# First version of a two-direction WKV mixer fused with a quantised-GELU FFN: fp16 weight rings with hi/lo activation splitting, hand-placed semaphores in hardware loops, and a run-time-selected fp32 path

A Trainium2 kernel in raw Bass, reviewed for correctness before it was run.

## The reference

~~~python
import numpy as np
import jax
import jax.numpy as jnp
def _softmax(x, axis=-1):
    return jax.nn.softmax(x, axis=axis)
def _gelu(x):
    return jax.nn.gelu(x, approximate=True)
def _silu(x):
    return jax.nn.silu(x)
def _sigmoid(x):
    return jax.nn.sigmoid(x)
def _layernorm(x, axis=-1, eps=1e-05):
    m = jnp.mean(x, axis=axis, keepdims=True)
    v = jnp.var(x, axis=axis, keepdims=True)
    return (x - m) / jnp.sqrt(v + eps)
def _scatter_add(tgt, idx, src, axis=0):
    return tgt.at[idx].add(src)
def _segment_sum(src, seg, n):
    return jax.ops.segment_sum(src, seg, n)
kernel_name = 'mk_adaln_ffn_d1_seqx_r2_f14d94'
def setup_inputs(seed: int=0):
    np.random.seed(seed)
    _w = jnp.asarray
    def _rec_inputs():
        import jax
        import jax.numpy as jnp
        _rk = jax.random.key(seed)
        x = -0.000125 + 0.9999 * jax.random.normal(jax.random.fold_in(_rk, 1), (4, 1024, 1024), jnp.float32)
        _lenS = 1024 - jax.random.randint(jax.random.fold_in(_rk, 7), (4,), 0, max(1, 1024 // 4) + 1, jnp.int32)
        _lenS2 = 1024 - jax.random.randint(jax.random.fold_in(_rk, 8), (4,), 0, max(1, 1024 // 4) + 1, jnp.int32)
        fside_BxSxS_0 = -1.52775e-05 + 0.999936 * jax.random.normal(jax.random.fold_in(_rk, 11), (4, 1024, 1024), jnp.float32)
        cond_512 = -5.03954e-05 + 1.00559 * jax.random.normal(jax.random.fold_in(_rk, 12), (4, 256), jnp.float32)
        return (x, fside_BxSxS_0, cond_512)
    x, fside_BxSxS_0, cond_512 = _rec_inputs()
    def _L0_cond_setup():
        import jax, jax.numpy as jnp
        from jax import lax
        import numpy as np
        B, T, C, TD = (8, 1024, 1024, 256)
        def _bi_wkv(r, k, v, w, u, time_emb):
            tf = jax.nn.sigmoid(jnp.sum(time_emb, axis=-1))[:, None, None]
            decay = jnp.exp(-jnp.exp(w.astype(jnp.float32)))[None, :] * (0.5 + 0.5 * tf[:, :, 0])
            kf = k.astype(jnp.float32)
            vf = v.astype(jnp.float32)
            ek = jnp.exp(jnp.minimum(kf, 30.0))
            ekv = ek * vf
            def step(carry, x):
                a, b = carry
                ekv_t, ek_t = x
                a = a * decay + ekv_t
                b = b * decay + ek_t
                return ((a, b), (a, b))
            ekv_t = jnp.swapaxes(ekv, 0, 1)
            ek_t = jnp.swapaxes(ek, 0, 1)
            init = (jnp.zeros_like(decay), jnp.zeros_like(decay))
            _, (nf, df) = lax.scan(step, init, (ekv_t, ek_t))
            _, (nb, db) = lax.scan(step, init, (ekv_t, ek_t), reverse=True)
            nf = jnp.swapaxes(nf, 0, 1)
            df = jnp.swapaxes(df, 0, 1)
            nb = jnp.swapaxes(nb, 0, 1)
            db = jnp.swapaxes(db, 0, 1)
            euk = jnp.exp(jnp.minimum(u.astype(jnp.float32)[None, None, :] + kf, 30.0))
            num = nf + nb - ekv + euk * vf
            den = df + db - ek + euk
            base = jax.nn.sigmoid(r.astype(jnp.float32)) * (num / jnp.maximum(den, 1e-08))
            out = base * (0.8 + 0.2 * tf)
            return out.astype(r.dtype)
        key = jax.random.key(seed)
        ks = jax.random.split(key, 6)
        return {'r': jax.random.normal(ks[0], (B, T, C), dtype=jnp.float32), 'k': jax.random.normal(ks[1], (B, T, C), dtype=jnp.float32), 'v': jax.random.normal(ks[2], (B, T, C), dtype=jnp.float32), 'w': jax.random.normal(ks[3], (C,), dtype=jnp.float32), 'u': jax.random.normal(ks[4], (C,), dtype=jnp.float32), 'time_emb': jax.random.normal(ks[5], (B, TD), dtype=jnp.float32)}
    _L0_cond_all = _L0_cond_setup()
    _L0_cond_in = {k: v for k, v in _L0_cond_all.items() if k in ('w', 'u')}
    del _L0_cond_all
    def _L0_ffn_setup():
        import jax, jax.numpy as jnp
        import numpy as np
        D_MODEL = 1024
        D_FF = 4096
        BATCH = 4
        SEQ = 1024
        MAX_EXP = 4
        NUM_BITS = 8
        C_CHUNKS = 2
        SCALE = 0.1
        def _pow2_ternary(key, out_dim, in_dim, max_exp):
            k1, k2 = jax.random.split(key)
            t = jax.random.randint(k1, (out_dim, in_dim), -1, 2).astype(jnp.float32)
            e = jax.random.randint(k2, (out_dim, in_dim), 0, max_exp + 1).astype(jnp.float32)
            return t * jnp.exp2(-e)
        def _lookup_act(h):
            total_bits = NUM_BITS * C_CHUNKS
            qmax = 2 ** (total_bits - 1) - 1
            qmin = -2 ** (total_bits - 1)
            q = jnp.clip(jnp.round(h / SCALE), qmin, qmax)
            return jax.nn.gelu(q * SCALE)
        key = jax.random.key(seed)
        kx, k1, k2 = jax.random.split(key, 3)
        x = jax.random.normal(kx, (BATCH, SEQ, D_MODEL), dtype=jnp.float32)
        W1 = _pow2_ternary(k1, D_FF, D_MODEL, MAX_EXP)
        W2 = _pow2_ternary(k2, D_MODEL, D_FF, MAX_EXP)
        return {'x': x, 'W1': W1, 'W2': W2}
    _L0_ffn_all = _L0_ffn_setup()
    _L0_ffn_in = {k: v for k, v in _L0_ffn_all.items() if k in ('W1', 'W2')}
    del _L0_ffn_all
    return {'x': x, 'fside_BxSxS_0': fside_BxSxS_0, 'cond_512': cond_512, 'L0_cond_w': _L0_cond_in['w'], 'L0_cond_u': _L0_cond_in['u'], 'L0_ffn_W1': _L0_ffn_in['W1'], 'L0_ffn_W2': _L0_ffn_in['W2']}
def reference(x, fside_BxSxS_0, cond_512, L0_cond_w, L0_cond_u, L0_ffn_W1, L0_ffn_W2):
    import jax
    import jax.numpy as jnp
    def _L0_cond_ref(r, k, v, w, u, time_emb):
        import jax, jax.numpy as jnp
        from jax import lax
        import numpy as np
        B, T, C, TD = (8, 1024, 1024, 256)
        def _bi_wkv(r, k, v, w, u, time_emb):
            tf = jax.nn.sigmoid(jnp.sum(time_emb, axis=-1))[:, None, None]
            decay = jnp.exp(-jnp.exp(w.astype(jnp.float32)))[None, :] * (0.5 + 0.5 * tf[:, :, 0])
            kf = k.astype(jnp.float32)
            vf = v.astype(jnp.float32)
            ek = jnp.exp(jnp.minimum(kf, 30.0))
            ekv = ek * vf
            def step(carry, x):
                a, b = carry
                ekv_t, ek_t = x
                a = a * decay + ekv_t
                b = b * decay + ek_t
                return ((a, b), (a, b))
            ekv_t = jnp.swapaxes(ekv, 0, 1)
            ek_t = jnp.swapaxes(ek, 0, 1)
            init = (jnp.zeros_like(decay), jnp.zeros_like(decay))
            _, (nf, df) = lax.scan(step, init, (ekv_t, ek_t))
            _, (nb, db) = lax.scan(step, init, (ekv_t, ek_t), reverse=True)
            nf = jnp.swapaxes(nf, 0, 1)
            df = jnp.swapaxes(df, 0, 1)
            nb = jnp.swapaxes(nb, 0, 1)
            db = jnp.swapaxes(db, 0, 1)
            euk = jnp.exp(jnp.minimum(u.astype(jnp.float32)[None, None, :] + kf, 30.0))
            num = nf + nb - ekv + euk * vf
            den = df + db - ek + euk
            base = jax.nn.sigmoid(r.astype(jnp.float32)) * (num / jnp.maximum(den, 1e-08))
            out = base * (0.8 + 0.2 * tf)
            return out.astype(r.dtype)
        return _bi_wkv(r, k, v, w, u, time_emb)
    def _L0_ffn_ref(x, W1, W2):
        import jax, jax.numpy as jnp
        import numpy as np
        D_MODEL = 1024
        D_FF = 4096
        BATCH = 4
        SEQ = 1024
        MAX_EXP = 4
        NUM_BITS = 8
        C_CHUNKS = 2
        SCALE = 0.1
        def _pow2_ternary(key, out_dim, in_dim, max_exp):
            k1, k2 = jax.random.split(key)
            t = jax.random.randint(k1, (out_dim, in_dim), -1, 2).astype(jnp.float32)
            e = jax.random.randint(k2, (out_dim, in_dim), 0, max_exp + 1).astype(jnp.float32)
            return t * jnp.exp2(-e)
        def _lookup_act(h):
            total_bits = NUM_BITS * C_CHUNKS
            qmax = 2 ** (total_bits - 1) - 1
            qmin = -2 ** (total_bits - 1)
            q = jnp.clip(jnp.round(h / SCALE), qmin, qmax)
            return jax.nn.gelu(q * SCALE)
        h = jnp.einsum('bsd,fd->bsf', x, W1)
        a = _lookup_act(h)
        return jnp.einsum('bsf,df->bsd', a, W2)
    x = x + _L0_ffn_ref(_L0_cond_ref(x, fside_BxSxS_0, fside_BxSxS_0, L0_cond_w, L0_cond_u, cond_512), L0_ffn_W1, L0_ffn_W2)
    return x
_drawn_inputs = setup_inputs
def setup_inputs(seed=0):
    import zlib
    import numpy as np
    out = dict(_drawn_inputs(seed))
    spreads = {}
    factors = {}
    for name, (base, spread) in spreads.items():
        noise = np.random.default_rng([zlib.crc32(name.encode()), seed]).standard_normal(out[name].shape)
        drawn = base * np.exp(spread * noise) if base else spread * noise
        out[name] = jnp.asarray(drawn.astype(out[name].dtype))
    for name, factor in factors.items():
        out[name] = (out[name] * factor).astype(out[name].dtype)
    return out
~~~

## The kernel

A first version; none has passed the check yet.

The kernel computes the bidirectional WKV gate one half-sequence at a time with prefix scans, and overlaps each half's scans with the FFN matmuls of the half before it. Weights are cast once to fp16 in DRAM and streamed through small rings. Activations are split into an fp16 high part and an fp16 remainder, so two fp16 matmuls give nearly fp32 accuracy. While it runs, the kernel compares every fp16 weight with its fp32 original and bounds the size of v. If either test fails, a flag sends every engine but GpSimd through a plain fp32 version that rewrites the output.

~~~python
from contextlib import ExitStack
import concourse.bass as bass
from concourse import mybir
P = 128
ALU = mybir.AluOpType
ACT = mybir.ActivationFunctionType
F16 = mybir.dt.float16
F32 = mybir.dt.float32
I16 = mybir.dt.int16
I32 = mybir.dt.int32
AX_X = mybir.AxisListType.X
CLIP = 30.0
EXP_CLIP = 10686474581524.463
DEN_MIN = 1e-8
QSTEP = 0.1
OUT_SCALE = 64.0
ACT_SCALE = 16.0
V_LIMIT = 1000.0
def adaln_ffn_kernel(nc, x, fside, cond, w, u, w1, w2, out):
    B, HALVES, CT, _, T = x.shape
    TD = cond.shape[1]
    STEPS = w1.shape[0]
    DT = w2.shape[0]
    FT = w2.shape[2]
    FPS = FT // STEPS
    BLOCKS = B * HALVES
    ITER = STEPS // 2
    CHUNK = FPS * CT * P
    PIECE = CHUNK // ITER
    assert DT == STEPS == CT and HALVES == 2 and FPS == 4 and CHUNK == FT * P
    with ExitStack() as ctx:
        def sb(name, shape, dt):
            return ctx.enter_context(nc.sbuf_tensor(name, shape, dt))
        def sem(name):
            return ctx.enter_context(nc.semaphore(name))
        w1_half = nc.dram_tensor("w1_half", [STEPS, P, CHUNK], F16).ap()
        w2_half = nc.dram_tensor("w2_half", [DT, P, CHUNK], F16).ap()
        w1_full = w1.rearrange("s p j c m -> s p (j c m)")
        w2_full = w2.rearrange("s p f m -> s p (f m)")
        w_ring = sb("w_ring", [P, 4, CHUNK], F16)
        act = sb("act", [P, FT, 2, T], F16)
        mix = sb("mix", [P, 2, CT, 2, T], F16)
        w1_ring = w_ring[:, 0:2, :].rearrange("p s (j c m) -> p s j c m", j=FPS, c=CT)
        w2_ring = w_ring[:, 2:4, :].rearrange("p s (f m) -> p s f m", f=FT)
        w_gen = w_ring[:, :, :].bitcast(F32).rearrange("p (s a) n -> p s (a n)", s=2)
        w1_gen = w_gen.rearrange("p s (j c m) -> p s j c m", j=FPS, c=CT)
        w2_gen = w_gen.rearrange("p s (f m) -> p s f m", f=FT)
        act_gen = act[:, :, :, :].bitcast(F32).rearrange("p f a t -> p f (a t)")
        mix_gen = mix[:, :, :, :, :].bitcast(F32).rearrange("p s c a t -> p s c (a t)")
        V = sb("V", [P, T], F32)
        R = sb("R", [P, T], F32)
        EK = sb("EK", [P, T], F32)
        BON = sb("BON", [P, T], F32)
        EKV = sb("EKV", [P, T], F32)
        NUM = sb("NUM", [P, T], F32)
        DEN = sb("DEN", [P, T], F32)
        VP = sb("VP", [P, T], F32)
        EKP = sb("EKP", [P, T], F32)
        EKVP = sb("EKVP", [P, T], F32)
        carry = sb("carry", [P, 2, CT], F32)
        q16 = sb("q16", [P, 2, T], I16)
        a32 = sb("a32", [P, 4, T], F32)
        xy = sb("xy", [P, 2, T], F32)
        chk_full = sb("chk_full", [P, PIECE], F32)
        chk_half = sb("chk_half", [P, PIECE], F16)
        w_sb = sb("w_sb", [P, CT], F32)
        u_sb = sb("u_sb", [P, CT], F32)
        cond_sb = sb("cond_sb", [P, B, TD], F32)
        tsum = sb("tsum", [P, B], F32)
        tf = sb("tf", [P, B], F32)
        dfac = sb("dfac", [P, B], F32)
        ogain = sb("ogain", [P, B], F32)
        ogain_gen = sb("ogain_gen", [P, B], F32)
        decay = sb("decay", [P, B, CT], F32)
        bad = sb("bad", [P, BLOCKS * 2 * ITER], F32)
        vsum = sb("vsum", [P, BLOCKS * CT], F32)
        verdict = sb("verdict", [P, 4], F32)
        ones = sb("ones", [P, 1], F32)
        flag = sb("flag", [1, 1], I32)
        h_ps = [ctx.enter_context(nc.psum_tensor(f"h_ps{j}", [P, T], F32)) for j in range(FPS)]
        y_ps = [ctx.enter_context(nc.psum_tensor(f"y_ps{j}", [P, T], F32)) for j in range(2)]
        f_ps = ctx.enter_context(nc.psum_tensor("f_ps", [P, 1], F32))
        s_const = sem("s_const")
        s_setup = sem("s_setup")
        s_w1cast = sem("s_w1cast")
        s_w2cast = sem("s_w2cast")
        s_v = sem("s_v")
        s_r = sem("s_r")
        s_vp = sem("s_vp")
        s_exps = sem("s_exps")
        s_expp = sem("s_expp")
        s_tanh = sem("s_tanh")
        s_ekp = sem("s_ekp")
        s_ekvp = sem("s_ekvp")
        s_denp = sem("s_denp")
        s_nump = sem("s_nump")
        s_ek = sem("s_ek")
        s_ekv = sem("s_ekv")
        s_bon = sem("s_bon")
        s_vchk = sem("s_vchk")
        s_vbon = sem("s_vbon")
        s_nfwd = sem("s_nfwd")
        s_dfwd = sem("s_dfwd")
        s_nbwd = sem("s_nbwd")
        s_dbwd = sem("s_dbwd")
        s_carry = sem("s_carry")
        s_num1 = sem("s_num1")
        s_den1 = sem("s_den1")
        s_num2 = sem("s_num2")
        s_den2 = sem("s_den2")
        s_den3 = sem("s_den3")
        s_rcp = sem("s_rcp")
        s_gate = sem("s_gate")
        s_out = sem("s_out")
        s_mixhi = sem("s_mixhi")
        s_mix = sem("s_mix")
        s_w1 = [sem(f"s_w1_{k}") for k in range(2)]
        s_w2 = [sem(f"s_w2_{k}") for k in range(2)]
        s_wgen = [sem(f"s_wgen_{k}") for k in range(2)]
        s_h = sem("s_h")
        s_q = [sem(f"s_q{j}") for j in range(FPS)]
        s_gelu = [sem(f"s_gelu{j}") for j in range(FPS)]
        s_ahi = [sem(f"s_ahi{j}") for j in range(FPS)]
        s_alo = [sem(f"s_alo{j}") for j in range(FPS)]
        s_y = sem("s_y")
        s_x = [sem(f"s_x{k}") for k in range(2)]
        s_res = [sem(f"s_res{k}") for k in range(2)]
        s_store = [sem(f"s_store{k}") for k in range(2)]
        s_chkload = sem("s_chkload")
        s_chk = sem("s_chk")
        s_vote = sem("s_vote")
        s_votes = sem("s_votes")
        s_flag = sem("s_flag")
        block = ctx.enter_context(nc.Block())
        def each_block(eng, do_block, first):
            with eng.Fori(0, B - 1) as b:
                do_block(first + 2 * b, b, b, 0)
                do_block(first + 2 * b + 1, b, b + 1, 1)
            do_block(first + BLOCKS - 2, B - 1, B - 1, 0)
            do_block(first + BLOCKS - 1, B - 1, None, 1)
        @block.sync
        def _(sp):
            sp.dma_start(w_sb[:], w).then_inc(s_const, 16)
            sp.dma_start(u_sb[:], u).then_inc(s_const, 16)
            sp.dma_start(cond_sb[:, :, :].rearrange("p b t -> p (b t)"),
                         cond.rearrange("(o b) t -> o (b t)", o=1).to_broadcast([P, B * TD])).then_inc(s_const, 16)
            def load_tile(g, pg, b, late, c):
                if late:
                    sp.wait_ge(s_ekvp, pg)
                    sp.dma_start(VP[:, :], fside[b, 0, c]).then_inc(s_vp, 16)
                v_from, r_from = fside[b, int(late), c], x[b, int(late), c]
                sp.wait_ge(s_gate, g)
                sp.dma_start(R[:, :], r_from).then_inc(s_r, 16)
                sp.dma_start(V[:, :], v_from).then_inc(s_v, 16)
            def load_check(n, phase, i):
                full, half = ((w1_full, w1_half), (w2_full, w2_half))[phase]
                sp.wait_ge(s_chk, 2 * ITER * n + ITER * phase + i)
                sp.dma_start(chk_full[:, :], full[n].rearrange("p (i m) -> i p m", i=ITER)[i]).then_inc(s_chkload, 16)
                sp.dma_start(chk_half[:, :], half[n].rearrange("p (i m) -> i p m", i=ITER)[i]).then_inc(s_chkload, 16)
            for c in range(CT):
                load_tile(c, c, 0, True, c)
            sp.wait_ge(s_w1cast, 16 * STEPS)
            for k in range(2):
                sp.dma_start(w_ring[:, k, :], w1_half[k]).then_inc(s_w1[k], 16)
            sp.wait_ge(s_w2cast, 16 * DT)
            for k in range(2):
                sp.dma_start(w_ring[:, 2 + k, :], w2_half[k]).then_inc(s_w2[k], 16)
            def residual(n, b, slot, i, k):
                sp.wait_ge(s_store[k], 16 * (ITER * n + i))
                sp.dma_start(xy[:, k, :], x[b, 1 - slot, 2 * i + k]).then_inc(s_x[k], 16)
            def store(n, b, slot, i, k):
                sp.wait_ge(s_res[k], ITER * n + i + 1)
                sp.dma_start(out[b, 1 - slot, 2 * i + k], xy[:, k, :]).then_inc(s_store[k], 16)
            def ffn_block(n, b, next_b, slot):
                for k in range(2):
                    residual(n, b, slot, 0, k)
                for i in range(ITER):
                    if next_b is not None:
                        load_tile(CT * (n + 1) + i, CT * next_b + i, next_b, slot == 1, i)
                    for k in range(2):
                        s = 2 * i + k
                        if not (next_b is None and i == ITER - 1):
                            sp.wait_ge(s_h, FT * n + FPS * (s + 1))
                            sp.dma_start(w_ring[:, k, :], w1_half[(s + 2) % STEPS]).then_inc(s_w1[k], 16)
                        if k == 0:
                            load_check(n, 0, i)
                for i in range(ITER):
                    if next_b is not None:
                        c = ITER + i
                        load_tile(CT * (n + 1) + c, CT * next_b + c, next_b, slot == 1, c)
                    for k in range(2):
                        d = 2 * i + k
                        if not (next_b is None and i == ITER - 1):
                            sp.wait_ge(s_y, DT * n + d + 1)
                            sp.dma_start(w_ring[:, 2 + k, :], w2_half[(d + 2) % DT]).then_inc(s_w2[k], 16)
                        if k == 0:
                            load_check(n, 1, i)
                        store(n, b, slot, i, k)
                        if i + 1 < ITER:
                            residual(n, b, slot, i + 1, k)
            each_block(sp, ffn_block, 0)
            for k in range(2):
                sp.wait_ge(s_store[k], 16 * ITER * BLOCKS)
            def general_block(n, b, next_b, slot):
                for c in range(CT):
                    load_tile(CT * n + c, CT * (B + b) + c, b, slot == 0, c)
                for k in range(2):
                    residual(n, b, slot, 0, k)
                for t in range(STEPS + DT):
                    k = t % 2
                    m = n - BLOCKS
                    if t < 2:
                        sp.wait_ge(s_y, DT * n)
                    elif t < STEPS + 2:
                        sp.wait_ge(s_h, FT * n + FPS * (t - 1))
                    else:
                        sp.wait_ge(s_y, DT * n + (t - STEPS - 1))
                    src = w1_full[t] if t < STEPS else w2_full[t - STEPS]
                    sp.dma_start(w_gen[:, k, :], src).then_inc(s_wgen[k], 16)
                    if t >= STEPS + 2:
                        d = t - STEPS - 2
                        store(n, b, slot, d // 2, k)
                        residual(n, b, slot, d // 2 + 1, k)
                for d in (DT - 2, DT - 1):
                    store(n, b, slot, d // 2, d % 2)
            sp.wait_ge(s_flag, 1)
            needs_general = sp.value_load(flag[0:1, 0:1], min_val=0, max_val=1)
            with sp.If(needs_general > 0):
                each_block(sp, general_block, BLOCKS)
                for k in range(2):
                    sp.wait_ge(s_store[k], 16 * ITER * 2 * BLOCKS)
        @block.gpsimd
        def _(pool):
            for c in range(STEPS):
                pool.dma_start(w1_half[c], w1_full[c]).then_inc(s_w1cast, 16)
            for d in range(DT):
                pool.dma_start(w2_half[d], w2_full[d]).then_inc(s_w2cast, 16)
            pool.wait_ge(s_w1cast, 16 * STEPS)
            pool.wait_ge(s_w2cast, 16 * DT)
        @block.tensor
        def _(pe):
            def hidden(n, i, weights, parts, loaded):
                pe.wait_ge(s_mix, CT * (n + 1))
                for k in range(2):
                    loaded(k)
                    for j in range(FPS):
                        pe.wait_ge(s_q[j], STEPS * n + 2 * i + k)
                        for c in range(CT):
                            for p, rhs in enumerate(parts(c)):
                                mm = pe.matmul(h_ps[j][:, :], weights[:, k, j, c, :], rhs,
                                               start=(c == 0 and p == 0),
                                               stop=(c == CT - 1 and p == len(parts(c)) - 1))
                        mm.then_inc(s_h, 1)
            def output(n, i, weights, parts, loaded, s_act):
                for k in range(2):
                    loaded(k)
                    pe.wait_ge(s_res[k], ITER * n + i)
                    for f in range(FT):
                        if k == 0:
                            pe.wait_ge(s_act[f % FPS], STEPS * n + f // FPS + 1)
                        for p, rhs in enumerate(parts(f)):
                            mm = pe.matmul(y_ps[k][:, :], weights[:, k, f, :], rhs,
                                           start=(f == 0 and p == 0),
                                           stop=(f == FT - 1 and p == len(parts(f)) - 1))
                    mm.then_inc(s_y, 1)
            def ffn_block(n, b, next_b, slot):
                with pe.Fori(0, ITER) as i:
                    hidden(n, i, w1_ring, lambda c: [mix[:, slot, c, p, :] for p in range(2)],
                           lambda k: pe.wait_ge(s_w1[k], 16 * (ITER * n + i + 1)))
                with pe.Fori(0, ITER) as i:
                    output(n, i, w2_ring, lambda f: [act[:, f, p, :] for p in range(2)],
                           lambda k: pe.wait_ge(s_w2[k], 16 * (ITER * n + i + 1)), s_alo)
            each_block(pe, ffn_block, 0)
            pe.wait_ge(s_vote, 5)
            pe.matmul(f_ps[0:1, 0:1], verdict[:, 3:4], ones[:, :], start=True, stop=True).then_inc(s_votes, 1)
            def general_block(n, b, next_b, slot):
                m = n - BLOCKS
                with pe.Fori(0, ITER) as i:
                    hidden(n, i, w1_gen, lambda c: [mix_gen[:, slot, c, :]],
                           lambda k: pe.wait_ge(s_wgen[k], 16 * (2 * ITER * m + i + 1)))
                with pe.Fori(0, ITER) as i:
                    output(n, i, w2_gen, lambda f: [act_gen[:, f, :]],
                           lambda k: pe.wait_ge(s_wgen[k], 16 * (2 * ITER * m + ITER + i + 1)), s_gelu)
            pe.wait_ge(s_flag, 1)
            needs_general = pe.value_load(flag[0:1, 0:1], min_val=0, max_val=1)
            with pe.If(needs_general > 0):
                each_block(pe, general_block, BLOCKS)
        @block.scalar
        def _(act_e):
            act_e.wait_ge(s_const, 48)
            nc.scalar.activation(w_sb[:, :], w_sb[:, :], ACT.Exp).then_inc(s_setup, 1)
            act_e.wait_ge(s_setup, 1)
            nc.scalar.activation(w_sb[:, :], w_sb[:, :], ACT.Exp, scale=-1.0).then_inc(s_setup, 1)
            act_e.wait_ge(s_setup, 3)
            nc.scalar.activation(tf[:, :], tsum[:, :], ACT.Tanh, scale=0.5).then_inc(s_setup, 1)
            def exps(g, pg, late, c):
                if late:
                    act_e.wait_ge(s_vp, 16 * (pg + 1))
                    act_e.wait_ge(s_dfwd, g)
                    nc.scalar.activation(EKP[:, :], VP[:, :], ACT.Exp).then_inc(s_expp, 1)
                act_e.wait_ge(s_v, 16 * (g + 1))
                act_e.wait_ge(s_den1, g)
                nc.scalar.activation(EK[:, :], V[:, :], ACT.Exp).then_inc(s_exps, 1)
                act_e.wait_ge(s_den2, g)
                nc.scalar.activation(BON[:, :], V[:, :], ACT.Exp, bias=u_sb[:, bass.ds(c, 1)]).then_inc(s_exps, 1)
            def tanh(g):
                act_e.wait_ge(s_r, 16 * (g + 1))
                nc.scalar.activation(R[:, :], R[:, :], ACT.Tanh, scale=0.5).then_inc(s_tanh, 1)
            def mix_hi(g, slot, c, used):
                act_e.wait_ge(s_out, g + 1)
                act_e.wait_ge(s_h, used)
                nc.scalar.activation(mix[:, slot, c, 0, :], NUM[:, :], ACT.Copy).then_inc(s_mixhi, 1)
            def quantise(n, i, p, scale):
                for t in (2 * p, 2 * p + 1):
                    j = t % FPS
                    act_e.wait_ge(s_h, FT * n + 2 * FPS * i + t + 1)
                    nc.scalar.activation(q16[:, t % 2, :], h_ps[j][:, :], ACT.Copy, scale=scale).then_inc(s_q[j], 1)
            def gelus(n, i, p):
                for t in (2 * p, 2 * p + 1):
                    j, s = t % FPS, STEPS * n + 2 * i + t // FPS
                    act_e.wait_ge(s_q[j], s + 1)
                    act_e.wait_ge(s_alo[j], s)
                    nc.scalar.activation(a32[:, j, :], q16[:, t % 2, :], ACT.Gelu_apprx_tanh, scale=QSTEP).then_inc(s_gelu[j], 1)
            def act_hi(n, i, p):
                for t in (2 * p, 2 * p + 1):
                    j, s = t % FPS, STEPS * n + 2 * i + t // FPS
                    act_e.wait_ge(s_gelu[j], s + 1)
                    nc.scalar.activation(act[:, 2 * FPS * i + t, 0, :], a32[:, j, :], ACT.Copy, scale=ACT_SCALE).then_inc(s_ahi[j], 1)
            with act_e.Fori(0, CT) as c:
                exps(c, c, True, c)
                tanh(c)
                mix_hi(c, 0, c, 0)
            def ffn_block(n, b, next_b, slot):
                late = slot == 1
                with act_e.Fori(0, ITER) as i:
                    g, pg = CT * (n + 1) + i, None if next_b is None else CT * next_b + i
                    for p in range(FPS):
                        quantise(n, i, p, 1.0 / QSTEP / OUT_SCALE)
                        gelus(n, i, p)
                        act_hi(n, i, p)
                        if p == 0 and next_b is not None:
                            exps(g, pg, late, i)
                        if p == 1 and next_b is not None:
                            tanh(g)
                    if next_b is not None:
                        mix_hi(g, 1 - slot, i, FT * n)
                if next_b is not None:
                    with act_e.Fori(0, ITER) as i:
                        g = CT * (n + 1) + ITER + i
                        exps(g, CT * next_b + ITER + i, late, ITER + i)
                        tanh(g)
                        mix_hi(g, 1 - slot, ITER + i, FT * n)
            each_block(act_e, ffn_block, 0)
            def general_block(n, b, next_b, slot):
                with act_e.Fori(0, CT) as c:
                    exps(CT * n + c, CT * (B + b) + c, slot == 0, c)
                    tanh(CT * n + c)
                with act_e.Fori(0, ITER) as i:
                    for p in range(FPS):
                        quantise(n, i, p, 1.0 / QSTEP)
                        for t in (2 * p, 2 * p + 1):
                            j, s = t % FPS, STEPS * n + 2 * i + t // FPS
                            act_e.wait_ge(s_q[j], s + 1)
                            nc.scalar.activation(act_gen[:, 2 * FPS * i + t, :], q16[:, t % 2, :],
                                                 ACT.Gelu_apprx_tanh, scale=QSTEP).then_inc(s_gelu[j], 1)
            act_e.wait_ge(s_flag, 1)
            needs_general = act_e.value_load(flag[0:1, 0:1], min_val=0, max_val=1)
            with act_e.If(needs_general > 0):
                each_block(act_e, general_block, BLOCKS)
        @block.vector
        def _(dve):
            v = nc.vector
            v.memset(ones[:, :], 1.0)
            dve.wait_ge(s_const, 48)
            dve.wait_ge(s_setup, 2)
            v.reduce_sum(tsum[:, :], cond_sb[:, :, :], AX_X).then_inc(s_setup, 1)
            dve.wait_ge(s_setup, 4)
            v.tensor_scalar(tf[:, :], tf[:, :], 0.5, 0.5, ALU.mult, ALU.add).then_inc(s_setup, 1)
            dve.wait_ge(s_setup, 5)
            v.tensor_scalar(dfac[:, :], tf[:, :], 0.5, 0.5, ALU.mult, ALU.add).then_inc(s_setup, 1)
            v.tensor_scalar(ogain_gen[:, :], tf[:, :], 0.2, 0.8, ALU.mult, ALU.add).then_inc(s_setup, 1)
            dve.wait_ge(s_setup, 7)
            v.tensor_scalar(ogain_gen[:, :], ogain_gen[:, :], 0.5, None, ALU.mult).then_inc(s_setup, 1)
            dve.wait_ge(s_setup, 8)
            v.tensor_scalar(ogain[:, :], ogain_gen[:, :], OUT_SCALE, None, ALU.mult).then_inc(s_setup, 1)
            for b in range(B):
                v.tensor_scalar(decay[:, b, :], w_sb[:, :], dfac[:, b:b + 1], None, ALU.mult).then_inc(s_setup, 1)
            dve.wait_ge(s_setup, 9 + B)
            def dec(b, c):
                return decay[:, b, bass.ds(c, 1)].to_broadcast([P, T])
            def prefix(g, pg, b, c):
                dve.wait_ge(s_expp, pg + 1)
                dve.wait_ge(s_dfwd, g)
                v.tensor_scalar(EKP[:, :], EKP[:, :], EXP_CLIP, None, ALU.min).then_inc(s_ekp, 1)
                dve.wait_ge(s_ekp, pg + 1)
                v.tensor_tensor(EKVP[:, :], EKP[:, :], VP[:, :], ALU.mult).then_inc(s_ekvp, 1)
                dve.wait_ge(s_ekvp, pg + 1)
                v.tensor_tensor_scan(EKP[:, :], dec(b, c), EKP[:, :], 0.0, ALU.mult, ALU.add).then_inc(s_denp, 1)
                v.tensor_tensor_scan(EKVP[:, :], dec(b, c), EKVP[:, :], 0.0, ALU.mult, ALU.add).then_inc(s_nump, 1)
            def weigh(g):
                dve.wait_ge(s_exps, 2 * g + 1)
                dve.wait_ge(s_mix, g)
                v.tensor_scalar(EK[:, :], EK[:, :], EXP_CLIP, None, ALU.min).then_inc(s_ek, 1)
                v.scalar_tensor_tensor(out=EKV[:, :], in0=V[:, :], scalar=1.0, in1=V[:, :], op0=ALU.mult, op1=ALU.mult,
                                       accum_out=vsum[:, bass.ds(g, 1)]).then_inc(s_vchk, 1)
                dve.wait_ge(s_ek, g + 1)
                dve.wait_ge(s_vchk, g + 1)
                v.tensor_tensor(EKV[:, :], EK[:, :], V[:, :], ALU.mult).then_inc(s_ekv, 1)
                dve.wait_ge(s_exps, 2 * g + 2)
                v.scalar_tensor_tensor(out=BON[:, :], in0=BON[:, :], scalar=EXP_CLIP, in1=EK[:, :],
                                       op0=ALU.min, op1=ALU.subtract).then_inc(s_bon, 1)
            def forward(g, pg, late, b, c):
                n0 = EKVP[:, T - 1:T] if late else 0.0
                d0 = EKP[:, T - 1:T] if late else 0.0
                if late:
                    dve.wait_ge(s_denp, pg + 1)
                    dve.wait_ge(s_nump, pg + 1)
                dve.wait_ge(s_ekv, g + 1)
                v.tensor_tensor_scan(NUM[:, :], dec(b, c), EKV[:, :], n0, ALU.mult, ALU.add).then_inc(s_nfwd, 1)
                v.tensor_tensor_scan(DEN[:, :], dec(b, c), EK[:, :], d0, ALU.mult, ALU.add).then_inc(s_dfwd, 1)
                dve.wait_ge(s_bon, g + 1)
                v.tensor_tensor(V[:, :], BON[:, :], V[:, :], ALU.mult).then_inc(s_vbon, 1)
            def backward(g, late, b, c):
                n0 = 0.0 if late else carry[:, 0, bass.ds(c, 1)]
                d0 = 0.0 if late else carry[:, 1, bass.ds(c, 1)]
                dve.wait_ge(s_nfwd, g + 1)
                v.tensor_tensor_scan(EKV[:, ::-1], dec(b, c), EKV[:, ::-1], n0, ALU.mult, ALU.add).then_inc(s_nbwd, 1)
                dve.wait_ge(s_dfwd, g + 1)
                v.tensor_tensor_scan(EK[:, ::-1], dec(b, c), EK[:, ::-1], d0, ALU.mult, ALU.add).then_inc(s_dbwd, 1)
            def keep_carry(g, c):
                v.tensor_copy(carry[:, 0, bass.ds(c, 1)], EKV[:, 0:1]).then_inc(s_carry, 1)
                v.tensor_copy(carry[:, 1, bass.ds(c, 1)], EK[:, 0:1]).then_inc(s_carry, 1)
            def sums(g, late, c):
                dve.wait_ge(s_nfwd, g + 1)
                dve.wait_ge(s_nbwd, g + 1)
                v.tensor_tensor(NUM[:, :], NUM[:, :], EKV[:, :], ALU.add).then_inc(s_num1, 1)
                dve.wait_ge(s_dfwd, g + 1)
                dve.wait_ge(s_dbwd, g + 1)
                if late:
                    keep_carry(g, c)
                v.tensor_tensor(DEN[:, :], DEN[:, :], EK[:, :], ALU.add).then_inc(s_den1, 1)
                dve.wait_ge(s_num1, g + 1)
                dve.wait_ge(s_vbon, g + 1)
                v.tensor_tensor(NUM[:, :], NUM[:, :], V[:, :], ALU.add).then_inc(s_num2, 1)
                dve.wait_ge(s_den1, g + 1)
                v.tensor_tensor(DEN[:, :], DEN[:, :], BON[:, :], ALU.add).then_inc(s_den2, 1)
                dve.wait_ge(s_den2, g + 1)
                v.tensor_scalar(DEN[:, :], DEN[:, :], DEN_MIN, None, ALU.max).then_inc(s_den3, 1)
                dve.wait_ge(s_num2, g + 1)
                dve.wait_ge(s_tanh, g + 1)
                v.scalar_tensor_tensor(out=NUM[:, :], in0=R[:, :], scalar=1.0, in1=NUM[:, :],
                                       op0=ALU.add, op1=ALU.mult).then_inc(s_gate, 1)
            def divide(g, b, gain, dst):
                dve.wait_ge(s_den3, g + 1)
                v.reciprocal(DEN[:, :], DEN[:, :]).then_inc(s_rcp, 1)
                dve.wait_ge(s_gate, g + 1)
                dve.wait_ge(s_rcp, g + 1)
                return v.scalar_tensor_tensor(out=dst, in0=NUM[:, :], scalar=gain[:, bass.ds(b, 1)],
                                              in1=DEN[:, :], op0=ALU.mult, op1=ALU.mult)
            def mix_lo(g, slot, c):
                dve.wait_ge(s_mixhi, g + 1)
                v.tensor_tensor(mix[:, slot, c, 1, :], NUM[:, :], mix[:, slot, c, 0, :],
                                ALU.subtract).then_inc(s_mix, 1)
            def tile_part(part, g, pg, late, b, c, slot):
                if part == 0:
                    if late:
                        prefix(g, pg, b, c)
                    weigh(g)
                if part == 1:
                    forward(g, pg, late, b, c)
                    backward(g, late, b, c)
                if part == 2:
                    sums(g, late, c)
                if part == 3:
                    divide(g, b, ogain, NUM[:, :]).then_inc(s_out, 1)
                    mix_lo(g, slot, c)
            def act_lo(n, i, p):
                for t in (2 * p, 2 * p + 1):
                    j, s = t % FPS, STEPS * n + 2 * i + t // FPS
                    dve.wait_ge(s_ahi[j], s + 1)
                    v.scalar_tensor_tensor(out=act[:, 2 * FPS * i + t, 1, :], in0=a32[:, j, :], scalar=ACT_SCALE,
                                           in1=act[:, 2 * FPS * i + t, 0, :], op0=ALU.mult,
                                           op1=ALU.subtract).then_inc(s_alo[j], 1)
            def result(n, i, k, scale):
                dve.wait_ge(s_y, DT * n + 2 * i + k + 1)
                dve.wait_ge(s_x[k], 16 * (ITER * n + i + 1))
                v.scalar_tensor_tensor(out=xy[:, k, :], in0=y_ps[k][:, :], scalar=scale, in1=xy[:, k, :],
                                       op0=ALU.mult, op1=ALU.add).then_inc(s_res[k], 1)
            def check(n, phase, i):
                at = 2 * ITER * n + ITER * phase + i
                dve.wait_ge(s_chkload, 32 * (at + 1))
                v.scalar_tensor_tensor(out=chk_half[:, :], in0=chk_full[:, :], scalar=1.0, in1=chk_half[:, :],
                                       op0=ALU.mult, op1=ALU.not_equal,
                                       accum_out=bad[:, bass.ds(at, 1)]).then_inc(s_chk, 1)
            with dve.Fori(0, CT) as c:
                for part in range(4):
                    tile_part(part, c, c, True, 0, c, 0)
            def ffn_block(n, b, next_b, slot):
                late = slot == 1
                with dve.Fori(0, ITER) as i:
                    for p in range(FPS):
                        act_lo(n, i, p)
                        if next_b is not None:
                            tile_part(p, CT * (n + 1) + i, CT * next_b + i, late, next_b, i, 1 - slot)
                    check(n, 0, i)
                with dve.Fori(0, ITER) as i:
                    for p in range(FPS):
                        if next_b is not None:
                            c = ITER + i
                            tile_part(p, CT * (n + 1) + c, CT * next_b + c, late, next_b, c, 1 - slot)
                        if p % 2 == 1:
                            result(n, i, p // 2, 1.0 / ACT_SCALE)
                    check(n, 1, i)
            each_block(dve, ffn_block, 0)
            dve.wait_ge(s_chk, 2 * ITER * BLOCKS)
            dve.wait_ge(s_vchk, BLOCKS * CT)
            v.reduce_sum(verdict[:, 0:1], bad[:, :], AX_X).then_inc(s_vote, 1)
            v.reduce_max(verdict[:, 1:2], vsum[:, :], AX_X).then_inc(s_vote, 1)
            dve.wait_ge(s_vote, 2)
            v.tensor_scalar(verdict[:, 2:3], verdict[:, 1:2], V_LIMIT ** 2, None, ALU.is_gt).then_inc(s_vote, 1)
            dve.wait_ge(s_vote, 3)
            v.tensor_tensor(verdict[:, 3:4], verdict[:, 0:1], verdict[:, 2:3], ALU.add).then_inc(s_vote, 1)
            dve.wait_ge(s_vote, 4)
            v.tensor_scalar(verdict[:, 3:4], verdict[:, 3:4], 1.0, None, ALU.min).then_inc(s_vote, 1)
            dve.wait_ge(s_votes, 1)
            v.tensor_scalar(flag[:, :], f_ps[0:1, 0:1], 1.0, None, ALU.min).then_inc(s_flag, 1)
            def general_block(n, b, next_b, slot):
                with dve.Fori(0, CT) as c:
                    g, pg, late = CT * n + c, CT * (B + b) + c, slot == 0
                    if late:
                        prefix(g, pg, b, c)
                    dve.wait_ge(s_exps, 2 * g + 1)
                    v.tensor_scalar(EK[:, :], EK[:, :], EXP_CLIP, None, ALU.min).then_inc(s_ek, 1)
                    dve.wait_ge(s_ek, g + 1)
                    v.tensor_tensor(EKV[:, :], EK[:, :], V[:, :], ALU.mult).then_inc(s_ekv, 1)
                    dve.wait_ge(s_exps, 2 * g + 2)
                    v.scalar_tensor_tensor(out=BON[:, :], in0=BON[:, :], scalar=EXP_CLIP, in1=EK[:, :],
                                           op0=ALU.min, op1=ALU.subtract).then_inc(s_bon, 1)
                    forward(g, pg, late, b, c)
                    backward(g, late, b, c)
                    sums(g, late, c)
                    divide(g, b, ogain_gen, mix_gen[:, slot, c, :]).then_inc(s_mix, 1)
                with dve.Fori(0, ITER) as i:
                    for k in range(2):
                        result(n, i, k, 1.0)
            dve.wait_ge(s_flag, 1)
            needs_general = dve.value_load(flag[0:1, 0:1], min_val=0, max_val=1)
            with dve.If(needs_general > 0):
                each_block(dve, general_block, BLOCKS)
def kernel(**inputs):
    import numpy as _np
    import concourse.bacc as _bacc
    from concourse import mybir as _mybir
    from concourse.bass_utils import run_bass_kernel_spmd as _run
    x, fside = _np.asarray(inputs["x"]), _np.asarray(inputs["fside_BxSxS_0"])
    w1, w2 = _np.asarray(inputs["L0_ffn_W1"]), _np.asarray(inputs["L0_ffn_W2"])
    B, S, C = x.shape
    F = w1.shape[0]
    CT, FT, T = C // 128, F // 128, S // 2
    def tiles(a):
        return a.reshape(B, 2, T, CT, 128).transpose(0, 1, 3, 4, 2)
    laid = {
        "x": tiles(x),
        "fside": tiles(fside),
        "cond": _np.asarray(inputs["cond_512"]),
        "w": _np.asarray(inputs["L0_cond_w"]).reshape(CT, 128).T,
        "u": _np.asarray(inputs["L0_cond_u"]).reshape(CT, 128).T,
        "w1": w1.reshape(FT // 4, 4, 128, CT, 128).transpose(0, 4, 1, 3, 2),
        "w2": w2.reshape(CT, 128, FT, 128).transpose(0, 3, 2, 1),
    }
    nc = _bacc.Bacc("TRN2", target_bir_lowering=False, num_devices=1)
    arrays, args = {}, []
    for name, a in laid.items():
        a = _np.ascontiguousarray(a)
        arrays[f"in_{name}_dram"] = a
        args.append(nc.dram_tensor(f"in_{name}_dram", a.shape, _mybir.dt.from_np(a.dtype), kind="ExternalInput").ap())
    out = nc.dram_tensor("out_0_dram", (B, 2, CT, 128, T), _mybir.dt.float32, kind="ExternalOutput").ap()
    adaln_ffn_kernel(nc, *args, out)
    r = _run(nc, [arrays], core_ids=[0])
    return r.results[0]["out_0_dram"].transpose(0, 1, 4, 2, 3).reshape(B, S, C)
~~~

## The check

The check is the build for the chip, then a run in the instruction-level simulator with its race detector on. The run must end, and the outputs must be finite and agree with the reference within bounds. The ways it can end:

A. it passes
B. a data race: two accesses to the same memory (SBUF, PSUM or DRAM) that nothing orders, a PSUM bank conflict among them
C. a semaphore race: a wait that different increments can meet, or an increment or clear that is not ordered with a wait and can change what the wait sees
D. deadlock or hang: instructions wait on each other for ever, whether the build finds the cycle, the simulator stops, or the run times out
E. NaN or inf turns up in an output or on the way
F. wrong values: finite, but they differ from the reference by more than the check allows
G. a read of memory that was never written or still holds another tile's data, or an access out of bounds
H. the build refuses the kernel: no space, an operand or instruction that the hardware rules do not allow, or a check of the builder such as low-precision accumulation
I. the chip stops the program with an error

## The review, before the run

Sizes: B=4, CT=8, T=512, STEPS=DT=8, FT=32, ITER=4, CHUNK=4096, eight blocks. SBUF use is about 177 KB per partition, under the roughly 208 KB available. PSUM holds four `h_ps` banks, two `y_ps` banks and `f_ps`, so seven of eight. There are about 70 semaphores.

**Weight rings.** Slot k of w1 is reloaded after `sp.wait_ge(s_h, FT * n + FPS * (s + 1))`, when all four groups of step s are done. PE waits `16 * (ITER * n + i + 1)`, which matches one load per k per trip. The w2 slots follow `s_y` in the same way. The last block skips its final prefetch. Each fp16 DRAM copy is read only after its own full cast total of 128.

**PSUM.** `h_ps[j]` is rewritten after `s_q[j]` reaches 8n+2i+k, one increment per step. `y_ps[k]` is rewritten after `s_res[k]` reaches 4n+i. Each bank has one open group.

**act, a32, q16.** `act_hi` follows `s_h` of block n, which PE reaches only after the output matmuls of block n-1. `a32[j]` is protected by `s_alo[j] >= s`. Before `q16` is rewritten, ACT has waited `s_gelu` in `act_hi`.

**mix.** Slot 1-slot is written under `s_h >= FT*n`, so its last readers are finished. PE waits `s_mix >= 8(n+1)`.

**Scan tiles.** R and V reload after `s_gate`, VP after `s_ekvp`, EK after `s_den1`, BON after `s_den2`, and EKP after `s_dfwd`. `weigh` waits `s_mix >= g`, which frees NUM, DEN and EKV. In-place steps wait on their own readers, for example `s_nfwd` before the reverse scan of EKV.

**DMA counts.** `s_chkload` takes two DMAs and is waited at 32(at+1), the full total. `s_const` is waited at its full 48. At each wait, `s_setup` has received every increment that can have been issued. `s_x` and `s_store` have one DMA in flight per k.

**Deadlock.** In trip i, SP issues the tile load, w1 for k=0, the check load, then w1 for k=1. ACT's `exps` needs only that tile load and tile g-1. DVE's part 0 comes after `act_lo` p=0, whose `act_hi` ACT finishes first. ACT p=2 needs `s_alo` from p=0, already issued. In phase two, `store` needs `s_res`, whose tile inputs were loaded earlier in the trip. No cycle was found. The last block has no tiles and balances.

**Uninitialised reads.** `bad` indices cover 0..63 and `vsum` covers all 64 tiles.

**Numerics.** The bonus term (euk-ek)·v matches the reference. The late half starts from the prefix scan, and the early half starts its reverse scan from `carry`. Weights are 0 or ±2^-e with e≤4, exact in fp16. The sum of v² is about 512 against a limit of 10^6, so the flag is 0 and the fp32 path does not run. Scaled mix and activation values stay below 65504. Rounding relies on the fp32-to-int16 write rounding to nearest. Truncation would cost around a percent.

**Least trust.** `keep_carry` increments `s_carry`, but nothing waits on it; `backward` reads `carry` a block later. The order comes from the later `s_den1` increment, which DVE waits on itself, plus VectorE's strict FIFO queue. The Trainium skill's PSUM page gives that FIFO property. The same argument covers `memset(ones)`, which has no increment, before PE's vote matmul. A detector that ignores in-order completion would report these. It would also reject matmul groups that increment only on their last instruction.

Builder risks are the negative-step `EKV[:, ::-1]`, register-valued waits in nested loops, and `accum_out` beside an fp16 output.

Chances: A 59%, B 11%, C 4%, D 3%, E 1%, F 6%, G 2%, H 13%, I 1%.

Forecast: A

## The result

The version passed the check.

## Why

The run ended, the race detector accepted every ordering it met, and the output agreed. The reasons below come from reading the code. No earlier try and no run with a part left out is shown.

**Scan tiles.** NUM is read by ACT in `mix_hi` and by DVE in `mix_lo`. `mix_lo` waits `s_mixhi` and raises `s_mix`. The next tile's `weigh` has `dve.wait_ge(s_mix, g)` before its first write, so EKV and then NUM are rewritten only after both reads. V and R reload under `sp.wait_ge(s_gate, g)`. The gate instruction follows waits on `s_num2` and `s_tanh`, and `s_num2` is raised by the last reader of V. Waiting on `s_bon` instead would have let the DMA overwrite V before `s_vbon` and `s_num2` had used it.

**Carry between halves.** The late half runs first, in slot 0, and `keep_carry` saves its reverse-scan ends. Nothing waits on `s_carry`. After the copies, DVE issues the addition that raises `s_den1` and then waits `dve.wait_ge(s_den1, g + 1)`. The reader in `backward` comes several tiles later. With in-order completion on one engine, that wait covers the copies, and the detector accepted it. The unsignalled `memset` of `ones` is covered in the same way by `pe.wait_ge(s_vote, 5)`.

**Weight rings.** Slot k is refilled with step s+2 after `s_h` reaches 32n+4(s+1), the last group that reads step s. Per k there is one prologue load, then 31 prefetches, since the final trip of the final block skips its own. That makes 32 loads and 512 counts. PE's last wait is 16·(4·7+3+1)=512. A guard that skipped one more prefetch would have left PE waiting for ever.

**Shared semaphores.** `s_chkload` counts two DMAs, which can finish in any order. The wait is for the full `32 * (at + 1)`, and the next pair is issued only after `s_chk`. A wait for 16 after the first load could have been met by a mixture of both transfers.

**act, a32, q16 and PSUM.** `a32[j]` is rewritten after `s_alo[j] >= s`. In the fp16 path, `act_hi` waits `s_gelu` before the next `quantise` writes `q16`. `h_ps[j]` waits `s_q[j]` and `y_ps[k]` waits `s_res[k]`. Each of the seven tensors has one open accumulation group at a time, and at [P, 512] fp32 each h and y tensor fills one bank.

**Verdict.** There are 8 prologue tiles and 7·8 more, which fill all 64 columns of `vsum`. The index `at` runs from 0 to 63 over `bad`. One missing column would have left memory that was never written, which the simulator fills with NaN, for a verdict reduction to read.

**Numerics.** `ogain` carries 64·0.5·(0.8+0.2·tf), `quantise` divides by 64·0.1, and `result` divides by 16, so the scales cancel. The weights are 0 or ±2^-e with e at most 4, which fp16 holds exactly. The hi/lo pairs restore most of the precision lost in the fp16 activations.

**Not settled.** By this arithmetic the flag is 0, because the weights compare equal and the sum of v² is near 512 against 10^6. No printed output shows the flag, so the fp32 path counts as built but not run. Its waits are therefore untested; for instance, `q16` there is rewritten with no wait on `s_gelu`. The pass also does not show the rounding rule of the int16 write on its own, only that the result was within bounds.

## On a chip

The simulator pass leaves open how a chip's ScalarE rounds when it writes `q16` as int16, and how its spline Exp, Tanh and Gelu compare with the simulator's; the Trainium skill's "ScalarE: Activation LUTs" says such results are not fp32-exact, while nothing shown gives the chip's integer rounding. The fp32 path, if the flag ever selected it, is also untested.

## The review in hindsight

The forecast was right. The step that decided it was working each wait out as a count: the ring slots at `16 * (ITER * n + i + 1)`, the check pair at its full total, and the 64 columns of `bad` and `vsum`. It also picked out `keep_carry` and the `memset` of `ones` as the orderings that rest on in-order completion, and named the later `s_den1` wait that carries the first.

Two steps were thin. "Truncation would cost around a percent" has no calculation behind it, so the int16 rounding risk was given a size with no working behind it. The fp32 path was set aside because the flag should be 0. That settles the run-time outcome for these inputs, but the path still had to be built. The review neither walked its waits nor noted that it rewrites `q16` with no wait on `s_gelu`, unlike the fp16 path.

## What to carry to other kernels

In a kernel with hand-placed semaphores, write each wait as a number over every trip, including the prologue and the skipped last prefetch, and compare it with the total of increments. When several DMAs share one semaphore, check that the wait asks for their full sum and that no further DMA on it can be in flight that is ordered neither after them nor after the wait. Where an increment is never waited on, look for a later increment that is, attached to a compute instruction of the same in-order engine (a DMA or a sequencer nop with no covering wait or drain before it does not serve): the Trainium skill's "VectorE: DVE Perf Modes" says that issue order alone does not make a same-engine read after write safe.
